# Buffer counts of the query and key stack rings in the attention phase

A Trainium2 kernel in Tile, reviewed for correctness before it was run.

## The reference

~~~python
import numpy as np
import jax
import jax.numpy as jnp
def _softmax(x, axis=-1):
    return jax.nn.softmax(x, axis=axis)
def _gelu(x):
    return jax.nn.gelu(x, approximate=True)
def _silu(x):
    return jax.nn.silu(x)
def _sigmoid(x):
    return jax.nn.sigmoid(x)
def _layernorm(x, axis=-1, eps=1e-05):
    m = jnp.mean(x, axis=axis, keepdims=True)
    v = jnp.var(x, axis=axis, keepdims=True)
    return (x - m) / jnp.sqrt(v + eps)
def _scatter_add(tgt, idx, src, axis=0):
    return tgt.at[idx].add(src)
def _segment_sum(src, seg, n):
    return jax.ops.segment_sum(src, seg, n)
kernel_name = 'mk_sandwich_d1_jaxref_r4_c457a6'
def setup_inputs(seed: int=0):
    np.random.seed(seed)
    _w = jnp.asarray
    def _L0_attn_setup():
        import jax, jax.numpy as jnp
        import numpy as np
        B, T, C, H = (2, 512, 256, 16)
        R = 32
        LORA_SCALE = 0.5
        HD = C // H
        def lora_linear(x, w, b, la, lb):
            return x @ w.T + b + LORA_SCALE * (x @ la.T @ lb.T)
        key = jax.random.key(seed)
        ks = jax.random.split(key, 8)
        std = 0.02
        return {'x': jax.random.normal(ks[0], (B, T, C), jnp.float32), 'w_attn': jax.random.normal(ks[1], (3 * C, C), jnp.float32) * std, 'b_attn': jnp.zeros((3 * C,), jnp.float32), 'la_attn': jax.random.normal(ks[2], (R, C), jnp.float32) * std, 'lb_attn': jax.random.normal(ks[3], (3 * C, R), jnp.float32) * std, 'w_proj': jax.random.normal(ks[4], (C, C), jnp.float32) * std, 'b_proj': jnp.zeros((C,), jnp.float32), 'la_proj': jax.random.normal(ks[5], (R, C), jnp.float32) * std, 'lb_proj': jax.random.normal(ks[6], (C, R), jnp.float32) * std}
    _L0_attn_in = _L0_attn_setup()
    def _L0_ffn_setup():
        import jax, jax.numpy as jnp
        import numpy as np
        GROUP = 16
        EPS = 1e-05
        def _dequant(q, scale):
            w = q.astype(jnp.float32) / 7.5 - 1.0
            return w * jnp.repeat(scale, GROUP, axis=1)
        def _qlora_linear(x, q, scale, bias, la, lb):
            w = _dequant(q, scale)
            base = jnp.einsum('btd,od->bto', x, w) + bias
            lora = jnp.einsum('btr,or->bto', jnp.einsum('btd,rd->btr', x, la), lb)
            return base + lora
        def _layernorm(x, g, b):
            mu = jnp.mean(x, axis=-1, keepdims=True)
            var = jnp.mean(jnp.square(x - mu), axis=-1, keepdims=True)
            return (x - mu) * jax.lax.rsqrt(var + EPS) * g + b
        key = jax.random.key(seed)
        ks = jax.random.split(key, 6)
        D, R, B, T = (256, 32, 8, 1024)
        x = jax.random.normal(ks[0], (B, T, D), dtype=jnp.float32)
        qweights = jax.random.randint(ks[1], (6, D, D), 0, 16, dtype=jnp.int32)
        scales = jax.random.uniform(ks[2], (6, D, D // GROUP), dtype=jnp.float32)
        biases = jax.random.normal(ks[3], (6, D), dtype=jnp.float32) * 0.02
        lora_a = jax.random.normal(ks[4], (6, R, D), dtype=jnp.float32) * 0.02
        lora_b = jax.random.normal(ks[5], (6, D, R), dtype=jnp.float32) * 0.02
        ln_gamma = jnp.ones((3, D), dtype=jnp.float32)
        ln_beta = jnp.zeros((3, D), dtype=jnp.float32)
        return {'x': x, 'qweights': qweights, 'scales': scales, 'biases': biases, 'lora_a': lora_a, 'lora_b': lora_b, 'ln_gamma': ln_gamma, 'ln_beta': ln_beta}
    _L0_ffn_in = _L0_ffn_setup()
    _d = {'L0_attn_x': _L0_attn_in['x'], 'L0_attn_w_attn': _L0_attn_in['w_attn'], 'L0_attn_b_attn': _L0_attn_in['b_attn'], 'L0_attn_la_attn': _L0_attn_in['la_attn'], 'L0_attn_lb_attn': _L0_attn_in['lb_attn'], 'L0_attn_w_proj': _L0_attn_in['w_proj'], 'L0_attn_b_proj': _L0_attn_in['b_proj'], 'L0_attn_la_proj': _L0_attn_in['la_proj'], 'L0_attn_lb_proj': _L0_attn_in['lb_proj'], 'L0_ffn_qweights': _L0_ffn_in['qweights'], 'L0_ffn_scales': _L0_ffn_in['scales'], 'L0_ffn_biases': _L0_ffn_in['biases'], 'L0_ffn_lora_a': _L0_ffn_in['lora_a'], 'L0_ffn_lora_b': _L0_ffn_in['lora_b'], 'L0_ffn_ln_gamma': _L0_ffn_in['ln_gamma'], 'L0_ffn_ln_beta': _L0_ffn_in['ln_beta']}
    _x0 = _d['L0_attn_x']
    _d['L0_attn_x'] = jax.random.normal(jax.random.fold_in(jax.random.key(seed), 1), (1, 4096, 256), dtype=_x0.dtype)
    del _x0
    return _d
def reference(L0_attn_x, L0_attn_w_attn, L0_attn_b_attn, L0_attn_la_attn, L0_attn_lb_attn, L0_attn_w_proj, L0_attn_b_proj, L0_attn_la_proj, L0_attn_lb_proj, L0_ffn_qweights, L0_ffn_scales, L0_ffn_biases, L0_ffn_lora_a, L0_ffn_lora_b, L0_ffn_ln_gamma, L0_ffn_ln_beta):
    def _L0_attn_ref(x, w_attn, b_attn, la_attn, lb_attn, w_proj, b_proj, la_proj, lb_proj):
        import jax, jax.numpy as jnp
        import numpy as np
        B, T, C, H = (2, 512, 256, 16)
        R = 32
        LORA_SCALE = 0.5
        HD = C // H
        def lora_linear(x, w, b, la, lb):
            return x @ w.T + b + LORA_SCALE * (x @ la.T @ lb.T)
        Bsz, Tlen, Cdim = x.shape
        qkv = lora_linear(x, w_attn, b_attn, la_attn, lb_attn)
        q, k, v = jnp.split(qkv, 3, axis=2)
        rs = lambda t: t.reshape(Bsz, Tlen, H, HD).transpose(0, 2, 1, 3)
        q, k, v = (rs(q), rs(k), rs(v))
        att = jnp.einsum('bhqd,bhkd->bhqk', q, k) * (1.0 / np.sqrt(HD))
        causal = jnp.tril(jnp.ones((Tlen, Tlen), dtype=bool))
        att = jnp.where(causal[None, None], att, -jnp.inf)
        att = jax.nn.softmax(att, axis=-1)
        y = jnp.einsum('bhqk,bhkd->bhqd', att, v)
        y = y.transpose(0, 2, 1, 3).reshape(Bsz, Tlen, Cdim)
        return lora_linear(y, w_proj, b_proj, la_proj, lb_proj)
    def _L0_ffn_ref(x, qweights, scales, biases, lora_a, lora_b, ln_gamma, ln_beta):
        import jax, jax.numpy as jnp
        import numpy as np
        GROUP = 16
        EPS = 1e-05
        def _dequant(q, scale):
            w = q.astype(jnp.float32) / 7.5 - 1.0
            return w * jnp.repeat(scale, GROUP, axis=1)
        def _qlora_linear(x, q, scale, bias, la, lb):
            w = _dequant(q, scale)
            base = jnp.einsum('btd,od->bto', x, w) + bias
            lora = jnp.einsum('btr,or->bto', jnp.einsum('btd,rd->btr', x, la), lb)
            return base + lora
        def _layernorm(x, g, b):
            mu = jnp.mean(x, axis=-1, keepdims=True)
            var = jnp.mean(jnp.square(x - mu), axis=-1, keepdims=True)
            return (x - mu) * jax.lax.rsqrt(var + EPS) * g + b
        h = x
        for blk in range(3):
            i0, i1 = (2 * blk, 2 * blk + 1)
            y = _qlora_linear(h, qweights[i0], scales[i0], biases[i0], lora_a[i0], lora_b[i0])
            y = _layernorm(y, ln_gamma[blk], ln_beta[blk])
            y = jax.nn.gelu(y, approximate=False)
            y = _qlora_linear(y, qweights[i1], scales[i1], biases[i1], lora_a[i1], lora_b[i1])
            h = y + h
        return h
    x = L0_attn_x
    x = x + _layernorm(_L0_attn_ref(_layernorm(x, axis=-1), L0_attn_w_attn, L0_attn_b_attn, L0_attn_la_attn, L0_attn_lb_attn, L0_attn_w_proj, L0_attn_b_proj, L0_attn_la_proj, L0_attn_lb_proj), axis=-1)
    x = x + _layernorm(_L0_ffn_ref(_layernorm(x, axis=-1), L0_ffn_qweights, L0_ffn_scales, L0_ffn_biases, L0_ffn_lora_a, L0_ffn_lora_b, L0_ffn_ln_gamma, L0_ffn_ln_beta), axis=-1)
    return x
_drawn_inputs = setup_inputs
def setup_inputs(seed=0):
    import zlib
    import numpy as np
    out = dict(_drawn_inputs(seed))
    spreads = {'L0_attn_b_attn': (0.0, 0.1),
     'L0_attn_b_proj': (0.0, 0.1),
     'L0_ffn_ln_gamma': (1.0, 0.2),
     'L0_ffn_ln_beta': (0.0, 0.1)}
    factors = {'L0_attn_la_attn': 8.0,
     'L0_attn_lb_attn': 8.0,
     'L0_attn_la_proj': 5.097,
     'L0_attn_lb_proj': 4.716,
     'L0_ffn_biases': 8.0,
     'L0_ffn_lora_a': 7.484,
     'L0_ffn_lora_b': 7.568}
    for name, (base, spread) in spreads.items():
        noise = np.random.default_rng([zlib.crc32(name.encode()), seed]).standard_normal(out[name].shape)
        drawn = base * np.exp(spread * noise) if base else spread * noise
        out[name] = jnp.asarray(drawn.astype(out[name].dtype))
    for name, factor in factors.items():
        out[name] = (out[name] * factor).astype(out[name].dtype)
    return out
~~~

## The kernel before

This version passed the check below.

~~~python
from contextlib import ExitStack
from functools import partial
from itertools import chain, islice
import concourse.bass as bass
import concourse.tile as tile
from concourse import mybir
from concourse._compat import with_exitstack
from concourse.bass import ds, ts
from concourse.masks import make_identity
F32 = mybir.dt.float32
I32 = mybir.dt.int32
F32R = mybir.dt.float32r
AF = mybir.ActivationFunctionType
ALU = mybir.AluOpType
AX = mybir.AxisListType
PSUM = bass.MemoryType.PSUM
DRAM = bass.MemoryType.DRAM
P = 128
NEG = -3.0e38
EPS = 1e-5
LEAD = 6
ORDER = (
    "1010451027632103021012342016023107234120431023750340511327470715263445610463206271753523"
    "640572046752142556701463746522157315674523603146543657363745465766775467"
)
@with_exitstack
def tile_layer(
    ctx: ExitStack,
    tc: tile.TileContext,
    x: bass.AP,
    w_attn_t: bass.AP,
    b_attn: bass.AP,
    la_attn: bass.AP,
    lb_attn_t: bass.AP,
    w_proj_t: bass.AP,
    b_proj: bass.AP,
    la_proj: bass.AP,
    lb_proj_t: bass.AP,
    qweights: bass.AP,
    scales: bass.AP,
    biases: bass.AP,
    lora_a: bass.AP,
    lora_b_t: bass.AP,
    ln_gamma: bass.AP,
    ln_beta: bass.AP,
    out: bass.AP,
):
    nc = tc.nc
    T, C = x.shape
    H, HD, R = 16, 16, 32
    G = H // 4
    CH = 512
    NT = CH // P
    NCH = T // CH
    NC = C // P
    NB = ln_gamma.shape[0]
    GS = C // scales.shape[2]
    VW = HD + 1
    LORA_SCALE = 0.5
    SM_SCALE = 1.0 / 4.0
    const = ctx.enter_context(tc.tile_pool(name="const", bufs=1))
    small = ctx.enter_context(tc.tile_pool(name="small", bufs=3))
    dram = ctx.enter_context(tc.tile_pool(name="dram", bufs=1, space=DRAM))
    first = ctx.enter_context(ExitStack())
    def until_phase_two(name, **where):
        return first.enter_context(tc.tile_pool(name=name, reuse_waits="tile", **where))
    prepared = until_phase_two("prepared", bufs=2)
    work = until_phase_two("work", bufs=2)
    kv = until_phase_two("kv", bufs=1)
    stacks = until_phase_two("stacks", bufs=2)
    ps_m = until_phase_two("ps_m", bufs=3, space=PSUM)
    ps_sc = until_phase_two("ps_sc", bufs=2, space=PSUM)
    ps_av = until_phase_two("ps_av", bufs=1, space=PSUM)
    def misc(name="misc"):
        return ps_m.tile([P, 512], F32, tag="one", name=name)
    def stage(shape, dtype=F32):
        return work.tile(shape, dtype, tag="stage", name="stage", bufs=3)
    ident = const.tile([P, P], F32, name="ident")
    make_identity(nc, ident)
    mask = const.tile([P, CH], F32, name="mask")
    nc.gpsimd.memset(mask, 0.0)
    nc.gpsimd.affine_select(
        out=mask[:, ds(CH - P, P)],
        in_=mask[:, ds(CH - P, P)],
        pattern=[[-1, P]],
        compare_op=ALU.is_ge,
        fill=NEG,
        base=0,
        channel_multiplier=1,
    )
    neg_half = const.tile([P, NT], F32, name="neg_half")
    nc.gpsimd.memset(neg_half, -0.5)
    maxima = [const.tile([P, NT, 2, HD * 4], F32, name=f"maxima{i}") for i in range(2)]
    for t in maxima:
        nc.gpsimd.memset(t, 0.0)
    ones = const.tile([P, 2, P], F32R, name="ones")
    xs = {}
    def load_x(ch):
        xs[ch] = prepared.tile([P, NT, C], F32, tag="x", name="x_sb")
        nc.sync.dma_start(xs[ch], x[ts(ch, CH), :].rearrange("(t p) c -> p t c", p=P))
    load_x(0)
    la_a = work.tile([R, 2, C], F32, tag="y", name="la_a", bufs=2)
    lb_a = prepared.tile([R, 4 * C], F32, tag="tok", name="lb_a")
    w_qkv = const.tile([P, NC, 3 * C], F32, name="w_qkv")
    w_p = const.tile([P, NC, C], F32, name="w_p")
    raws = [stage([P, NC, C]) for _ in range(4)]
    def load_weight(i, queue):
        src = w_proj_t if i == 3 else w_attn_t[:, ts(i, C)]
        queue.dma_start(raws[i], src.rearrange("(c p) o -> p c o", p=P))
    def fold(i, cs=range(NC)):
        for c in cs:
            ps = misc()[:, :C]
            nc.tensor.matmul(
                ps,
                lhsT=la_a[:, i // 3, ts(c, P)],
                rhs=lb_a[:, ts(i, C)],
                start=True,
                stop=True,
            )
            dst = w_p[:, c, :] if i == 3 else w_qkv[:, c, ts(i, C)]
            nc.vector.tensor_tensor(dst, ps, raws[i][:, c, :], ALU.add)
    nc.scalar.dma_start(la_a[:, 0, :], la_attn)
    nc.scalar.dma_start(lb_a[:, 0 : 3 * C], lb_attn_t)
    load_weight(0, nc.scalar)
    load_weight(1, nc.scalar)
    b_row = work.tile([1, 2 * C], F32, tag="o", name="b_row", bufs=2)
    nc.sync.dma_start(b_row, b_attn[0 : 2 * C].rearrange("(a o) -> a o", a=1))
    load_weight(2, nc.sync)
    load_x(1)
    nc.vector.tensor_scalar(la_a[:, 0, :], la_a[:, 0, :], LORA_SCALE, None, ALU.mult)
    where = const.tile([P, 2], F32, name="where")
    b_all = const.tile([P, 8], F32, name="b_all")
    b_qk, b_stack = b_all[:, :4], b_all[:, 4:]
    is_low = const.tile([P, 2], F32, name="is_low")
    b_low = const.tile([P, 4], F32, name="b_low")
    w_stack = work.tile([P, NC, 2, 2 * P], F32, tag="p", name="w_stack", bufs=5)
    b_four = work.tile([1, 4 * P], F32, tag="o", name="b_four", bufs=2)
    def four_times(engine, dst, src):
        engine.tensor_copy(
            dst.rearrange("p (h r d) -> p h r d", r=4, d=HD),
            src.rearrange("p (h r d) -> p h r d", r=1, d=HD).to_broadcast(
                [dst.shape[0], 4, 4, HD]
            ),
        )
    def stack_weights(i):
        for c in range(NC):
            four_times(nc.gpsimd, w_stack[:, c, i, :], w_qkv[:, c, ds(i * C, 4 * HD)])
    def small_constants():
        for i in range(2):
            four_times(nc.vector, b_four[:, ts(i, 2 * P)], b_row[:, ds(i * C, 4 * HD)])
        ps = misc()
        for i in range(4):
            nc.tensor.matmul(
                ps[:, i : i + 1],
                lhsT=b_row[:, ts(i, P)],
                rhs=ident[0:1, 0:1],
                start=True,
                stop=True,
            )
            nc.tensor.matmul(
                ps[:, 4 + i : 5 + i],
                lhsT=b_four[:, ts(i, P)],
                rhs=ident[0:1, 0:1],
                start=True,
                stop=True,
            )
        nc.vector.tensor_copy(b_all, ps[:, :8])
        rows = ident.rearrange("p (i m n d) -> p i m n d", m=2, n=2, d=HD)
        nc.vector.tensor_reduce(is_low[:, 0:1], rows[:, :, 1], AX.XYZ, ALU.add)
        nc.vector.tensor_reduce(is_low[:, 1:2], rows[:, :, :, 1], AX.XYZ, ALU.add)
        nc.vector.tensor_tensor(
            b_low.rearrange("p (i q) -> p i q", q=2),
            b_stack.rearrange("p (i q) -> p i q", q=2),
            is_low.rearrange("p (i q) -> p i q", q=1).to_broadcast([P, 2, 2]),
            ALU.mult,
        )
        picks = ident.rearrange("p (i q) -> p i q", i=2)
        for p in range(2):
            nc.vector.tensor_reduce(
                where[:, p : p + 1], picks[:, :, ds(2 * p, 2)], AX.XY, ALU.add
            )
        nc.vector.tensor_copy(
            ones, where.rearrange("p (a b) -> p a b", b=1).to_broadcast([P, 2, P])
        )
    b_p = const.tile([P, 1, C], F32, name="b_p")
    f_vecs = const.tile([P, NC, 3 * NB], F32, name="f_vecs")
    def for_phase_two():
        nc.sync.dma_start(la_a[:, 1, :], la_proj)
        nc.sync.dma_start(lb_a[:, 3 * C :], lb_proj_t)
        load_weight(3, nc.sync)
        nc.sync.dma_start(b_p[:, 0, :], b_proj.partition_broadcast(P))
        b_v = small.tile([P, NC, 1], F32, tag="b_v", name="b_v", bufs=1)
        nc.sync.dma_start(b_v[:, :, 0], b_attn[ds(2 * C, C)].rearrange("(c p) -> p c", p=P))
        f_rows = const.tile([3 * NB, C], F32, name="f_rows")
        nc.sync.dma_start(f_rows[0:NB, :], ln_gamma)
        nc.sync.dma_start(f_rows[NB : 2 * NB, :], ln_beta)
        for b in range(NB):
            nc.sync.dma_start(
                f_rows[2 * NB + b : 2 * NB + b + 1, :], biases[2 * b + 1 : 2 * b + 2, :]
            )
        yield
        nc.vector.tensor_scalar(la_a[:, 1, :], la_a[:, 1, :], LORA_SCALE, None, ALU.mult)
        for c in range(NC):
            fold(3, [c])
            yield
        rows = work.tile([P, NC, P], F32, tag="o", name="rows", bufs=2)
        nc.vector.tensor_copy(rows, b_v.to_broadcast([P, NC, P]))
        ps = misc()[:, :C]
        for c in range(NC):
            nc.tensor.matmul(
                ps, lhsT=rows[:, c, :], rhs=w_p[:, c, :], start=c == 0, stop=c == NC - 1
            )
        nc.vector.tensor_tensor(b_p[:, 0, :], b_p[:, 0, :], ps, ALU.add)
        yield
        ps = misc()
        for c in range(NC):
            nc.tensor.transpose(
                ps[:, ts(c, 3 * NB)], f_rows[:, ts(c, P)], ident[: 3 * NB, : 3 * NB]
            )
        nc.vector.tensor_copy(f_vecs.rearrange("p c n -> p (c n)"), ps[:, : NC * 3 * NB])
        yield
    w_f = [const.tile([P, NC, C], F32, name=f"w_f{i}") for i in range(2 * NB)]
    def ffn_weight(i):
        raw = stage([P, NC, C], I32)
        nc.sync.dma_start(raw, qweights[i].rearrange("(c p) d -> p c d", p=P))
        sc = small.tile([P, NC * C // GS, 1], F32, tag="sc", name="sc", bufs=2)
        for c in range(NC):
            n = C // GS
            nc.sync.dma_start(sc[:, ts(c, n), 0], scales[i, ts(c, P), :])
        lab = work.tile([R, 2, C], F32, tag="y", name="lab", bufs=2)
        nc.sync.dma_start(lab[:, 0, :], lora_a[i])
        nc.sync.dma_start(lab[:, 1, :], lora_b_t[i])
        yield
        w = stage([P, NC * C // GS, GS])
        nc.gpsimd.tensor_scalar(
            w.rearrange("p g e -> p (g e)"),
            raw.rearrange("p c d -> p (c d)"),
            1.0 / 7.5,
            -1.0,
            ALU.mult,
            ALU.add,
        )
        nc.gpsimd.tensor_tensor(w, w, sc.to_broadcast([P, NC * C // GS, GS]), ALU.mult)
        wv = w.rearrange("p (c g) e -> p c (g e)", c=NC)
        yield
        for c in range(NC):
            ps = misc()[:, :C]
            nc.tensor.matmul(
                ps, lhsT=lab[:, 0, ts(c, P)], rhs=lab[:, 1, :], start=True, stop=False
            )
            for o in range(NC):
                nc.tensor.matmul(
                    ps[:, ts(o, P)],
                    lhsT=wv[:, o, ts(c, P)],
                    rhs=ident,
                    start=False,
                    stop=o == NC - 1,
                )
            nc.scalar.copy(w_f[i][:, c, :], ps)
            yield
    def row_stats(mv, src, tiles=range(NT)):
        for t in tiles:
            st = small.tile([P, 6], F32, tag="st", name="st", bufs=4)
            nc.vector.bn_stats(st, src[:, t, :])
            nc.vector.bn_aggr(mv[:, t, :], st)
    def row_scales(mv, rstd, shift):
        nc.gpsimd.tensor_scalar(shift, mv[:, :, 1], EPS, None, ALU.add)
        nc.gpsimd.tensor_tensor(rstd, shift, neg_half, ALU.pow)
        nc.gpsimd.tensor_tensor(shift, mv[:, :, 0], rstd, ALU.mult)
        nc.gpsimd.tensor_scalar(shift, shift, -1.0, None, ALU.mult)
    def scaled(dst, src, rstd, shift, tiles=range(NT)):
        for t in tiles:
            nc.scalar.activation(
                dst[:, t, :],
                src[:, t, :],
                AF.Identity,
                bias=shift[:, t : t + 1],
                scale=rstd[:, t : t + 1],
            )
    def to_features(src, c):
        ps = misc()
        for t in range(NT):
            nc.tensor.transpose(ps[:, ts(t, P)], src[:, t, ts(c, P)], ident)
        return ps
    def tok():
        return prepared.tile([P, NT, C], F32, tag="tok", name="tok")
    vs, ys = {}, {}
    kds, qds, qss, kss = {}, {}, {}, {}
    def project(xnT, f, i, dst):
        halves = [
            prepared.tile([P, CH], F32R, tag=f"half{n}", name=f"half{n}", bufs=4) for n in range(2)
        ]
        ps = misc()
        for c in range(NC):
            nc.tensor.matmul(
                ps,
                lhsT=w_qkv[:, c, ds(i * C + f * P, P)],
                rhs=xnT[:, c, :],
                start=c == 0,
                stop=c == NC - 1,
            )
        bias = b_qk[:, 2 * i + f : 2 * i + f + 1]
        nc.scalar.activation(halves[0], ps, AF.Identity, bias=bias, scale=1.0)
        nc.vector.scalar_tensor_tensor(
            halves[1],
            ps,
            bias,
            halves[0].bitcast(F32),
            ALU.add,
            ALU.subtract,
        )
        rows = dst.rearrange("(h r d) t -> r h d t", r=4, d=HD)[:, ds(f * P // HD, P // HD)]
        for r in range(4):
            half = halves[r % 2 if i else r // 2]
            nc.sync.dma_start(rows[r].bitcast(F32), half.bitcast(F32))
    def stack(xnT, i, pair, t):
        ps = misc()
        for c in range(NC):
            nc.tensor.matmul(
                ps,
                lhsT=w_stack[:, c, i, ts(pair, P)],
                rhs=xnT[:, c, :],
                start=c == 0,
                stop=c == NC - 1,
            )
        dst = t[:, pair, :]
        at = 2 * i + pair
        nc.scalar.activation(
            dst, ps, AF.Identity, bias=b_low[:, at : at + 1], scale=is_low[:, i : i + 1]
        )
        nc.vector.scalar_tensor_tensor(
            dst,
            ps,
            b_stack[:, at : at + 1],
            dst.bitcast(F32),
            ALU.add,
            ALU.subtract,
        )
    def fetch(tag, src, g, bufs):
        t = stacks.tile([P, 2, CH], F32R, tag=tag, name=tag, bufs=bufs)
        nc.sync.dma_start(
            t.bitcast(F32), src.rearrange("(g p r) t -> g r p t", g=G, p=2)[g].bitcast(F32)
        )
        return t
    def prep(ch):
        mv = small.tile([P, NT, 2], F32, tag="mv", name="mv")
        rstd, shift = (small.tile([P, NT], F32, tag=n, name=n) for n in ("rstd", "shift"))
        pieces = [range(0, NT, 2), range(1, NT, 2)]
        for tiles in pieces:
            row_stats(mv, xs[ch], tiles)
            yield
        row_scales(mv, rstd, shift)
        xn = tok()
        for tiles in pieces:
            scaled(xn, xs[ch], rstd, shift, tiles)
            yield
        if ch and ch + 1 < NCH:
            load_x(ch + 1)
        xnT = prepared.tile([P, NC, CH], F32, tag="xnT", name="xnT")
        for c in range(NC):
            nc.scalar.copy(xnT[:, c, :], to_features(xn, c))
            yield
        qds[ch] = dram.tile([4 * C, CH], F32R, tag="qd", name="qd", bufs=3)
        kds[ch] = dram.tile([4 * C, CH], F32R, name=f"kd{ch}")
        vs[ch] = kv.tile([P, NT, H * VW + HD], F32, name=f"v{ch}")
        for f in range(NC):
            for i in range(2):
                project(xnT, f, i, (qds, kds)[i][ch])
                yield
            if ch == f == 0:
                qss[0, 0], k0 = (
                    stacks.tile([P, 2, CH], F32R, tag=tag, name=tag, bufs=bufs)
                    for tag, bufs in (("qs", 3), ("ks", 11))
                )
                kss[0, 0] = {0: k0}
                qss[0, 1], kss[0, 1] = fetch("qs", qds[0], 1, 3), {0: fetch("ks", kds[0], 1, 11)}
                for pair in range(2):
                    for i in range(2):
                        stack(xnT, i, pair, k0 if i else qss[0, 0])
                        yield
        v = vs[ch]
        heads = v[:, :, : H * VW].rearrange("p t (h e) -> p t h e", e=VW)
        nc.gpsimd.memset(heads[:, :, :, HD : HD + 1], 1.0)
        nc.gpsimd.memset(v[:, :, H * VW :], 0.0)
        for t0 in range(0, NT, 2):
            ps = misc().rearrange("p (t o) -> p t o", t=2)
            for i in range(2):
                for c in range(NC):
                    nc.tensor.matmul(
                        ps[:, i, :],
                        lhsT=xnT[:, c, ts(t0 + i, P)],
                        rhs=w_qkv[:, c, 2 * C :],
                        start=c == 0,
                        stop=c == NC - 1,
                    )
            nc.scalar.copy(
                heads[:, t0 : t0 + 2, :, 0:HD], ps.rearrange("p t (h d) -> p t h d", d=HD)
            )
            yield
    mss = {}
    groups = [(ch, g) for ch in range(NCH) for g in range(G)]
    def stacks_of(ch, g, kc):
        if (ch, g) not in qss:
            qss[ch, g], kss[ch, g] = fetch("qs", qds[ch], g, 3), {}
        if kc not in kss[ch, g]:
            kss[ch, g][kc] = fetch("ks", kds[kc], g, 11)
    def maxima_of(ch, g):
        stacks_of(ch, g, ch)
        qs, ks = qss[ch, g], kss[ch, g]
        parts = small.tile([P, NT, 4, NCH], F32, tag="parts", name="parts", bufs=2)
        own = [(ch, [(3, pair, 0, CH)]) for pair in range(2)]
        own += [(ch, [(2, pair, 0, 3 * P), (0, pair, 3 * P, P)]) for pair in range(2)]
        own += [(ch, [(1, pair, 2 * P * pair, 2 * P) for pair in range(2)])]
        uses = [
            (kc, [(t, pair, 0, CH)]) for kc in range(ch) for t in range(NT) for pair in range(2)
        ]
        every = len(uses) // len(own) + 1
        for i, use in enumerate(own):
            uses.insert(i * every, use)
        for n, (kc, use) in enumerate(uses):
            stacks_of(ch, g, kc)
            if kc + 1 < ch:
                stacks_of(ch, g, kc + 1)
            elif kc + 1 == ch and (ch, g) != groups[-1] or not ch:
                following = groups[ch * G + g + 1]
                stacks_of(*following, following[0])
            pss = [misc("sc_max") for _ in range(2)]
            for t, pair, at, w in use:
                for i in range(2):
                    rows = ds(64 * i, 64)
                    nc.tensor.matmul(
                        pss[i][:, ds(at, w)],
                        lhsT=qs[rows, pair, ts(t, P)],
                        rhs=ks[kc][rows, pair, :w],
                        start=True,
                        stop=True,
                    )
            for i, ps in enumerate(pss):
                for t, pair, at, w in use:
                    part = parts[:, t, 2 * pair + i, kc : kc + 1]
                    if kc < ch:
                        nc.vector.tensor_reduce(part, ps, AX.X, ALU.max)
                        continue
                    masked = small.tile([P, CH], F32, tag="masked", name="masked", bufs=1)
                    nc.vector.tensor_tensor_reduce(
                        out=masked[:, :w],
                        in0=ps[:, ds(at, w)],
                        in1=mask[:, CH - w :],
                        scale=1.0,
                        scalar=NEG,
                        op0=ALU.add,
                        op1=ALU.max,
                        accum_out=part,
                    )
            if n < len(uses) - 1:
                yield
        top = small.tile([P, NT, 4], F32, tag="top", name="top", bufs=2)
        nc.vector.tensor_reduce(
            top.rearrange("p t j -> p (t j)"),
            parts.rearrange("p t j k -> p (t j) k")[:, :, : ch + 1],
            AX.X,
            ALU.max,
            negate=True,
        )
        m = maxima[(ch * G + g) % 2]
        high, low = (m[:, :, :, ds(n, 2, 2)].rearrange("p t i q -> p t q i") for n in range(2))
        top = top.rearrange("p t (q i) -> p t q i", i=2)
        nc.vector.tensor_copy(high.bitcast(F32R), top)
        nc.vector.tensor_tensor(low, top, high, ALU.subtract)
        yield
    def spread_maxima(ch, g):
        m = maxima[(ch * G + g) % 2]
        ps = misc()
        for t in range(NT):
            nc.tensor.transpose(
                ps[:, ts(t, P)], m[:, t, :, :].rearrange("p i e -> p (i e)"), ident
            )
        ms = work.tile([P, CH], F32R, tag="ms", name="ms", bufs=2)
        nc.scalar.copy(ms, ps)
        mss[ch, g] = ms
    avs, outs, yds = {}, {}, {}
    def uses_of(ch):
        own = NT * ch
        uses = [[(own, pair, 0)] for pair in range(2)]
        uses += [[(own + 1, pair, 0), (own + 3, pair, 3 * P)] for pair in range(2)]
        uses += [[(own + 2, pair, 2 * P * pair) for pair in range(2)]]
        return uses + [[(kt, pair, 0)] for kt in range(own) for pair in range(2)]
    def pieces_of(ch):
        own = NT * ch
        return [[own], [own + 1, own + 3], [own + 2], *([kt] for kt in range(own))]
    def first_query(ch, kt):
        return max(0, kt - NT * ch) * P
    found = {}
    def scores(ch, g, use):
        qs, ks, ms = qss[ch, g], kss[ch, g], mss[ch, g]
        ps = ps_sc.tile([P, 2, 512], F32, tag="sc", name="sc_exp")
        for kt, pair, at in use:
            c0 = first_query(ch, kt)
            for i in range(2):
                rows = ds(64 * i, 64)
                nc.tensor.matmul(
                    ps[:, i, ds(at, CH - c0)],
                    lhsT=ks[kt // NT][rows, pair, ts(kt % NT, P)],
                    rhs=qs[rows, pair, c0:],
                    start=True,
                    stop=False,
                )
            for i in range(2):
                rows = ds(64 * i, 64)
                nc.tensor.matmul(
                    ps[:, i, ds(at, CH - c0)],
                    lhsT=ones[rows, pair, :],
                    rhs=ms[rows, c0:],
                    start=False,
                    stop=True,
                )
        pr = work.tile([P, 2, CH], F32, tag="p", name="probs", bufs=5)
        nc.scalar.activation(pr, ps, AF.Exp, scale=SM_SCALE)
        for kt, pair, at in use:
            if kt >= NT * ch:
                nc.gpsimd.affine_select(
                    out=pr[:, :, ds(at, P)],
                    in_=pr[:, :, ds(at, P)],
                    pattern=[[0, 2], [1, P]],
                    compare_op=ALU.is_ge,
                    fill=0.0,
                    base=0,
                    channel_multiplier=-1,
                )
            found[ch, g, kt, pair] = pr, at - first_query(ch, kt)
    def values(ch, g, piece):
        pieces = pieces_of(ch)
        if piece == 0:
            avs[ch, g] = ps_av.tile([P, CH], F32, tag="av", name="av")
        av = avs[ch, g]
        for kt in pieces[piece]:
            c0 = first_query(ch, kt)
            for j in range(4):
                pr, shift = found[ch, g, kt, j // 2]
                nc.tensor.matmul(
                    av[ts(j, 32), c0:],
                    lhsT=vs[kt // NT][:, kt % NT, ds((4 * g + j) * VW, 32)],
                    rhs=pr[:, j % 2, c0 + shift : CH + shift],
                    start=piece == 0,
                    stop=piece == len(pieces) - 1,
                )
        if piece == len(pieces) - 1:
            o = outs[ch, g] = work.tile([P, CH], F32, tag="o", name="o", bufs=2)
            nc.scalar.copy(o, avs.pop((ch, g)))
    def finish(ch, g):
        o = outs.pop((ch, g))
        ps = misc()
        for t in range(NT):
            nc.tensor.transpose(ps[:, ts(t, P)], o[:, ts(t, P)], ident)
        rows = ps.rearrange("p (t j e) -> p t j e", t=NT, e=32)
        rden = small.tile([P, NT, 4, 1], F32, tag="rden", name="rden", bufs=2)
        nc.vector.reciprocal(rden, rows[:, :, :, HD : HD + 1])
        if g == 0:
            ys[ch] = work.tile([P, NT, C], F32, tag="y", name="y", bufs=2)
        nc.vector.tensor_tensor(
            ys[ch][:, :, ts(g, 4 * HD)].rearrange("p t (j d) -> p t j d", d=HD),
            rows[:, :, :, 0:HD],
            rden.to_broadcast([P, NT, 4, HD]),
            ALU.mult,
        )
        if g == G - 1:
            yds[ch] = dram.tile([P, NT, C], F32, name=f"yd{ch}")
            nc.sync.dma_start(yds[ch], ys.pop(ch))
    def tail(ch, kept, work, psum, b_f1):
        def banks():
            return psum.tile([P, 2, 512], F32, tag="ps", name="ps")
        def tok():
            return work.tile([P, NT, C], F32, tag="u", name="u", bufs=10)
        def features(src):
            ps = banks()
            for c in range(NC):
                for t in range(NT):
                    nc.tensor.transpose(ps[:, c, ts(t, P)], src[:, t, ts(c, P)], ident)
            return ps
        def linear(srcT, w):
            ps = banks().rearrange("p b (t o) -> p (b t) o", t=2)
            for t in range(NT):
                for c in range(NC):
                    nc.tensor.matmul(
                        ps[:, t, :],
                        lhsT=srcT[:, c, ts(t, P)],
                        rhs=w[:, c, :],
                        start=c == 0,
                        stop=c == NC - 1,
                    )
            return ps
        def norm_of(src, shift="shift"):
            mv = kept.tile([P, NT, 2], F32, tag="mv", name="mv")
            rstd, shift = (
                kept.tile([P, NT], F32, tag=name, name=name) for name in ("rstd", shift)
            )
            row_stats(mv, src)
            row_scales(mv, rstd, shift)
            return rstd, shift
        y = work.tile([P, NT, C], F32, tag="y", name="y", bufs=NCH)
        nc.gpsimd.dma_start(y, yds[ch])
        xt = kept.tile([P, NT, C], F32, tag="xt", name="xt")
        nc.sync.dma_start(xt, x[ts(ch, CH), :].rearrange("(t p) c -> p t c", p=P))
        yield
        yT = work.tile([P, NC, CH], F32, tag="fm", name="fm", bufs=7)
        nc.scalar.copy(yT, features(y))
        yield
        a = tok()
        nc.vector.tensor_tensor(a, linear(yT, w_p), b_p.to_broadcast([P, NT, C]), ALU.add)
        rstd, shift_a = norm_of(a, "shift_a")
        yield
        for t in range(NT):
            nc.vector.scalar_tensor_tensor(
                xt[:, t, :], a[:, t, :], rstd[:, t : t + 1], xt[:, t, :], ALU.mult, ALU.add
            )
        rstd, shift = norm_of(xt)
        yield
        h = tok()
        scaled(h, xt, rstd, shift)
        yield
        hT = kept.tile([P, NC, CH], F32, tag="hT", name="hT")
        nc.scalar.copy(hT, features(h))
        yield
        for b in range(NB):
            u = tok()
            nc.vector.tensor_tensor(
                u,
                linear(hT, w_f[2 * b]),
                b_f1[:, b : b + 1, :].to_broadcast([P, NT, C]),
                ALU.add,
            )
            rstd, shift = norm_of(u)
            yield
            scaled(u, u, rstd, shift)
            yield
            gT = work.tile([P, NC, CH], F32, tag="fm", name="fm", bufs=7)
            ps = features(u)
            for c in range(NC):
                nc.scalar.activation(
                    gT[:, c, :],
                    ps[:, c, :],
                    AF.Gelu,
                    bias=f_vecs[:, c, NB + b : NB + b + 1],
                    scale=f_vecs[:, c, b : b + 1],
                )
            yield
            ps = banks()
            for o in range(NC):
                for c in range(NC):
                    nc.tensor.matmul(
                        ps[:, o, :],
                        lhsT=w_f[2 * b + 1][:, c, ts(o, P)],
                        rhs=gT[:, c, :],
                        start=c == 0,
                        stop=c == NC - 1,
                    )
            for o in range(NC):
                nc.vector.scalar_tensor_tensor(
                    hT[:, o, :],
                    ps[:, o, :],
                    f_vecs[:, o, 2 * NB + b : 2 * NB + b + 1],
                    hT[:, o, :],
                    ALU.add,
                    ALU.add,
                )
            yield
        ps = banks().rearrange("p b (t c) -> p (b t) c", t=2)
        for t in range(NT):
            for c in range(NC):
                nc.tensor.transpose(ps[:, t, ts(c, P)], hT[:, c, ts(t, P)], ident)
        rstd, shift = norm_of(ps)
        nc.gpsimd.tensor_tensor(shift, shift, shift_a, ALU.add)
        yield
        z = tok()
        scaled(z, ps, rstd, shift)
        yield
        nc.vector.tensor_tensor(z, z, xt, ALU.add)
        nc.sync.dma_start(out[ts(ch, CH), :].rearrange("(t p) c -> p t c", p=P), z)
    def run(steps):
        for _ in steps:
            pass
    def steps_of(steps, count):
        for _ in range(count):
            next(steps, None)
    begin = [0]
    for ch, _ in groups:
        begin.append(begin[-1] + len(uses_of(ch)))
    dues = []
    for n, (ch, g) in enumerate(groups):
        since, until = (
            max(0, begin[i] - (LEAD if i > G else LEAD // 2)) if i >= 0 else 0 for i in (n - 1, n)
        )
        steps = len(uses_of(ch))
        dues += [since + i * (until - since) // steps for i in range(steps)]
    stream = chain.from_iterable(maxima_of(*group) for group in groups)
    computing = ("PE", "DVE", "Activation", "Pool")
    computing = {getattr(mybir.EngineType, e) for e in computing}
    with tc.manual_schedule(engines=computing):
        made = 0
        def maxima_until(use, between=iter(())):
            nonlocal made
            while made < len(dues) and dues[made] <= use:
                next(stream)
                made += 1
                for step in islice(between, 1):
                    step()
        own, following, late = prep(0), prep(1), for_phase_two()
        small_constants()
        steps_of(own, 2)
        for i in range(2):
            fold(i)
        steps_of(own, 2)
        for i in range(2):
            stack_weights(i)
        steps_of(own, 2)
        steps_of(following, 2)
        steps_of(own, 1)
        steps_of(following, 1)
        steps_of(own, 1)
        steps_of(following, 1)
        steps_of(own, 4)
        for i, _ in enumerate(uses_of(0)):
            next(stream)
            made += 1
            if i:
                steps_of(own, 1)
            else:
                fold(2)
        steps_of(late, 1)
        spread_maxima(0, 0)
        others, count, done, until = iter(()), 0, 0, 1
        def others_of(ch):
            others, count, until = iter(()), 0, (G - 1) * len(uses_of(ch)) - 2 * LEAD
            if ch == 0:
                two_on, weights = prep(2), ffn_weight(0)
                next(weights)
                apart = [following, following, following, following, late, following, late]
                apart += [following, late, *[following] * 2, late, *[two_on] * 6]
                apart += [two_on, weights, two_on, weights, two_on, weights, *[two_on] * 3]
                return (next(s, None) for s in apart), len(apart), G * len(uses_of(ch))
            if ch + 2 < NCH:
                others, count = chain(others, prep(ch + 2)), count + 12
            if ch < 2 * NB:
                weights = ffn_weight(ch)
                next(weights)
                others, count = chain(others, weights), count + 3
            return others, count, until
        every = [(n, i) for n, group in enumerate(groups) for i in range(len(uses_of(group[0])))]
        behind = []
        for turn in range(0, len(every), 2):
            ready = len(behind)
            for n, i in every[turn : turn + 2]:
                ch, g = groups[n]
                uses = uses_of(ch)
                scores(ch, g, uses[i])
                for piece, kts in enumerate(pieces_of(ch)):
                    last = max(j for j, use in enumerate(uses) if any(k[0] in kts for k in use))
                    if last == i:
                        behind.append((ch, g, piece))
            taken = []
            for n, i in every[turn : turn + 2]:
                ch, g = groups[n]
                size = len(uses_of(ch))
                if g == i == 0:
                    others, count, until = others_of(ch)
                    done = 0
                if i == 3 and n:
                    taken.append(partial(finish, *groups[n - 1]))
                if i == max(3, size - 3) and n + 1 < len(groups):
                    taken.append(partial(spread_maxima, *groups[n + 1]))
                if i != 3 and i != size - 3:
                    now = count * min(g * size + i + 1, until) // until - done
                    done += now
                    taken += [partial(next, others, None)] * now
            more = iter([step for step in taken[1:] if step.args[0] is others])
            maxima_until(turn, more)
            for step in taken[:1]:
                step()
            for piece in behind[:ready]:
                values(*piece)
            del behind[:ready]
            maxima_until(turn + 1, more)
            for step in more:
                step()
            for step in taken[1:]:
                if step.args[0] is not others:
                    step()
        for piece in behind:
            values(*piece)
        finish(*groups[-1])
    first.close()
    def of_phase_two(name, **where):
        return ctx.enter_context(tc.tile_pool(name=name, reuse_waits="tile", **where))
    work = of_phase_two("turned", bufs=4)
    kept = of_phase_two("kept", bufs=NCH)
    psum = of_phase_two("ps", bufs=4, space=PSUM)
    b_f1 = kept.tile([P, NB, C], F32, name="b_f1", bufs=1)
    for b in range(NB):
        nc.sync.dma_start(b_f1[:, b, :], biases[2 * b].partition_broadcast(P))
    steps = [tail(ch, kept, work, psum, b_f1) for ch in range(NCH)]
    run(next(s) for s in steps)
    with tc.manual_schedule(engines=computing):
        for ch in ORDER:
            next(steps[int(ch)], None)
_SHAPE = (1, 4096, 256)
def kernel(**inputs):
    import concourse.bacc as bacc
    import numpy as np
    from concourse.bass_utils import run_bass_kernel_spmd
    a = {k.split("_", 2)[2]: np.asarray(v) for k, v in inputs.items()}
    given = {
        "x": a["x"].reshape(_SHAPE[1:]),
        "w_attn_t": a["w_attn"].T,
        "b_attn": a["b_attn"],
        "la_attn": a["la_attn"],
        "lb_attn_t": a["lb_attn"].T,
        "w_proj_t": a["w_proj"].T,
        "b_proj": a["b_proj"],
        "la_proj": a["la_proj"],
        "lb_proj_t": a["lb_proj"].T,
        "qweights": a["qweights"],
        "scales": a["scales"],
        "biases": a["biases"],
        "lora_a": a["lora_a"],
        "lora_b_t": a["lora_b"].transpose(0, 2, 1),
        "ln_gamma": a["ln_gamma"],
        "ln_beta": a["ln_beta"],
    }
    nc = bacc.Bacc("TRN2", target_bir_lowering=False, num_devices=1)
    arrays, args = {}, []
    for name, v in given.items():
        v = np.ascontiguousarray(v)
        arrays[f"in_{name}_dram"] = v
        args.append(
            nc.dram_tensor(
                f"in_{name}_dram", v.shape, mybir.dt.from_np(v.dtype), kind="ExternalInput"
            ).ap()
        )
    args.append(nc.dram_tensor("out_dram", _SHAPE[1:], F32, kind="ExternalOutput").ap())
    with tile.TileContext(nc) as tc:
        tile_layer(tc, *args)
    r = run_bass_kernel_spmd(nc, [arrays], core_ids=[0])
    return r.results[0]["out_dram"].reshape(_SHAPE)
~~~

## The change

The attention phase reads its queries and keys from stacked tiles, `qs` and `ks`, that are fetched from DRAM ahead of the maxima pass and kept until the exponential pass has used them. The change gives the query ring a fourth slot so that the next group's queries can be fetched earlier. It takes that slot from the key ring, which goes from eleven to ten. Each slot is 4 KiB per partition, so the pool's size stays the same.

~~~diff
--- before.py
+++ after.py
@@ -369,12 +369,12 @@
                 yield
             if ch == f == 0:
                 qss[0, 0], k0 = (
                     stacks.tile([P, 2, CH], F32R, tag=tag, name=tag, bufs=bufs)
-                    for tag, bufs in (("qs", 3), ("ks", 11))
+                    for tag, bufs in (("qs", 4), ("ks", 10))
                 )
                 kss[0, 0] = {0: k0}
-                qss[0, 1], kss[0, 1] = fetch("qs", qds[0], 1, 3), {0: fetch("ks", kds[0], 1, 11)}
+                qss[0, 1], kss[0, 1] = fetch("qs", qds[0], 1, 4), {0: fetch("ks", kds[0], 1, 10)}
                 for pair in range(2):
                     for i in range(2):
                         stack(xnT, i, pair, k0 if i else qss[0, 0])
                         yield
@@ -400,11 +400,11 @@
     mss = {}
     groups = [(ch, g) for ch in range(NCH) for g in range(G)]
     def stacks_of(ch, g, kc):
         if (ch, g) not in qss:
-            qss[ch, g], kss[ch, g] = fetch("qs", qds[ch], g, 3), {}
+            qss[ch, g], kss[ch, g] = fetch("qs", qds[ch], g, 4), {}
         if kc not in kss[ch, g]:
-            kss[ch, g][kc] = fetch("ks", kds[kc], g, 11)
+            kss[ch, g][kc] = fetch("ks", kds[kc], g, 10)
     def maxima_of(ch, g):
         stacks_of(ch, g, ch)
         qs, ks = qss[ch, g], kss[ch, g]
         parts = small.tile([P, NT, 4, NCH], F32, tag="parts", name="parts", bufs=2)
~~~

## The check

The check is the build for the chip, then a run in the instruction-level simulator with its race detector on. The run must end, and the outputs must be finite and agree with the reference within bounds. The ways it can end:

A. it passes
B. a data race: two accesses to the same memory (SBUF, PSUM or DRAM) that nothing orders, a PSUM bank conflict among them
C. a semaphore race: a wait that different increments can meet, or an increment or clear that is not ordered with a wait and can change what the wait sees
D. deadlock or hang: instructions wait on each other for ever, whether the build finds the cycle, the simulator stops, or the run times out
E. NaN or inf turns up in an output or on the way
F. wrong values: finite, but they differ from the reference by more than the check allows
G. a read of memory that was never written or still holds another tile's data, or an access out of bounds
H. the build refuses the kernel: no space, an operand or instruction that the hardware rules do not allow, or a check of the builder such as low-precision accumulation
I. the chip stops the program with an error

## The review, before the run

**What moves.** Only the `bufs` values of the tags `qs` and `ks` change, and they change at every call: the paired `stacks.tile`, the two `fetch` calls in `prep`, and both calls in `stacks_of`. Fourteen slots remain fourteen, so SBUF space is unaffected. Shapes, dtypes, arithmetic, PSUM tags and the DRAM tiles `qd`/`kd` are untouched. Tile still derives the waits.

**Query ring.** At the start of a group's maxima, three query tiles are live: the group finishing its scores, the group about to start them, and the group whose maxima begin. Four slots are enough.

**Key ring.** A `ks` tile lives from its fetch, through its group's maxima, to its last use in `scores`. Compute engines sit under `tc.manual_schedule(engines=computing)`, so PE follows code order. A tile's first PE read must therefore not need a slot that only a later PE instruction frees.

Both passes have 5 + 8·ch uses per group. In `scores`, own keys occupy uses 0 to 4, and block kc occupies uses 5+8kc to 12+8kc. From group 6 on, the maxima of group n start at `begin[n-1] - LEAD`, with LEAD = 6. They therefore begin while group n-2 (its last key block) still has scores to run and group n-1 has not started any.

Take group (7,1):
- `begin` for (7,0) is 4·(5+13+21+29+37+45+53) = 812.
- The span is 61 for 61 steps, so maxima step i is due at 806 + i.
- Step 0 reads the own block. Step 1, due at 807, is the first read of `ks[0]`: with `every` = 56//5+1 = 12, own uses sit at positions 0, 12, 24, 36 and 48.

In turn 806, PE issues scores 806 and 807, then `maxima_until(806)`, some values, and `maxima_until(807)`. At that last point these key tiles are live:
- (6,3): block 5. Scores 808 to 811 are uses 49 to 52, kt 22 and 23, so they still read it. That is 1 tile.
- (7,0): blocks 0 to 7. Its maxima are complete and its scores start at 812. That is 8 tiles.
- (7,1): the own block, already read at step 0 and needed again. That is 1 tile.
- (7,1): block 0, needed now. That is 1 tile.

The total is 11. Eleven slots fit exactly; ten do not. The fetch of (7,1) block 0 waits for a release. The earliest possible release is (6,3) block 5, which follows score 811, but that score is behind the maxima matmul in PE order, and the matmul waits for the fetch. This is a cycle.

Prefetching on the sync queue cannot help, because no slot exists to prefetch into. Fourth-slot slack in `qs` cannot help either, since tags do not share slots.

**Smaller chunks.** At the same point in chunk 6 the count is 1+7+2 = 10, which fits. Group (7,0) also peaks at 10: 1+7+2 at its start, then 10 each time a further block is first read. The cycle appears first at (7,1), and the 11-tile count recurs at (7,2) and (7,3).

**Safe elsewhere.** PSUM use is unchanged: three `one`, two double-bank `sc` and one `av` come to eight banks. The `dues` count still equals the generator's yields. The first group's `qs`/`k0` are fully written by `stack` on both pairs. No uninitialised read or numeric change is introduced.

**Least trusted place.** `kss[ch, g][kc] = fetch("ks", kds[kc], g, 10)` against `begin[i] - (LEAD if i > G else LEAD // 2)`. Only a PE order looser than code order would save it.

A 7%, B 0.5%, C 0.5%, D 90%, E 0.3%, F 0.4%, G 0.5%, H 0.6%, I 0.2%.

Forecast: D.

## The result

The version deadlocked.

~~~text
DeadlockException: Deadlock detected!
Tile qs_18043 (needed by I-18044, InstDMACopy from kernel.py::341) is waiting for a slot of tag 'qs' (without tag= or offset=, a tile's tag is its name) of pool 'stacks' (bufs=4); all of that tag's slots are held by qs_14194, qs_15075, qs_16024, qs_17025.
Tile ks_16161 (needed by I-16162, InstDMACopy from kernel.py::341) is waiting for a slot of tag 'ks' (without tag= or offset=, a tile's tag is its name) of pool 'stacks' (bufs=10); all of that tag's slots are held by ks_14935, ks_15077, ks_15212, ks_15214, ks_15347, ks_15508, ks_15644, ks_15752, ks_15888, ks_16026.
If the tiles on a line above must be live at the same time, raise bufs= for their tag or give some of them another tag.
  line 840, in kernel: with tile.TileContext(nc) as tc:
~~~

## Why

**The lines.** The fault is the key ring at ten slots: `for tag, bufs in (("qs", 4), ("ks", 10))`, `fetch("ks", kds[0], 1, 10)` and `fetch("ks", kds[kc], g, 10)`. The kernel needs eleven key tiles at once in chunk 7.

**Which tiles the message names.** This count takes tile numbers to rise in code order.

- `stacks_of` makes a group's `qs` and own `ks` together. The pairs `qs_15075`/`ks_15077` and `qs_16024`/`ks_16026` therefore open two successive groups.
- At its first earlier block, `maxima_of` fetches block 0 and block 1 together, which gives `ks_15212` and `ks_15214`. It then fetches one block ahead each time: 15347, 15508, 15644, 15752 and 15888.
- That makes seven earlier blocks, 0 to 6, before the next group's pair. So the group of `qs_15075` lies in chunk 7.
- Three later `qs` tiles follow it (16024, 17025, 18043), and a chunk has four groups. It is therefore (7,0), and `qs_14194` belongs to (6,3).
- `ks_14935` comes just before the (7,0) pair, so it is the last block that (6,3) fetched, block 5.
- `ks_16161` follows `ks_16026` by 135, as `ks_15212` follows `ks_15077`. It is block 0 of (7,1).

The ten holders are thus one tile of (6,3), eight of (7,0) and the own block of (7,1).

**The order.**

1. `begin` of (7,0) is 812 and LEAD is 6, so maxima step i of (7,1) is due at 806 + i.
2. Step 1 is the first read of block 0. It is issued in turn 806 by `maxima_until(turn + 1, more)`, after scores 806 and 807.
3. Scores 808 to 811 come in the next two turns. They are uses 49 to 52 of (6,3), that is kt 22 and 23, and they read block 5.
4. The (7,0) blocks are needed by scores from 812 on, and the own block of (7,1) later still.

In PE code order, the matmul that needs `ks_16161` therefore stands before the last reader of every one of the ten holders. `tc.manual_schedule(engines=computing)` keeps PE in that order. The fetch waits for a release, the release waits for later PE work, and that work stands behind the matmul that waits for the fetch.

**The `qs` line is a bystander.** In code, the fetch of `qs_18043` is made during the maxima of (7,2), long after score 811, the last reader of `qs_14194`. It waits only because PE is stuck. No earlier PE instruction needs it, so it forms no cycle of its own. The sync engine is not in `computing`. This fits the fourth slot having gone to `qs_17025`, whose fetch stands later in code than that of `ks_16161`.

**Repair.** No repaired version is shown after this one. The smallest change is to put the `ks` count back to 11 at its three places. With `qs` also back to 3, that is the version before the change, which passed. It cures the cycle: block 0 of (7,1) takes the eleventh slot, PE reaches score 811, and block 5 is released.

Keeping `qs` at 4 with `ks` at 11 is not run. It needs one more 4 KiB slot per partition, and whether that fits is not shown. The `qs` numbers have nothing to do with the cycle.

**Not settled.** The message names waiting DMAs and holders but not the PE instructions. The PE half of the cycle comes from the code.

## On a chip

The build finds the cycle, so no program reaches a chip. If the same order were written out with semaphores, PE and the sync queue would wait on each other for ever; the Trainium skill, "Debugging Trainium Hangs", lists an unsatisfiable set of semaphore waits as a cause of hangs. The cycle itself rests on the code and the tool's message; no chip run is shown.

## The review in hindsight

The forecast was right, and the cause was named to the tile. The deciding step was the count at one point in PE order: "At that last point these key tiles are live", giving 1 + 8 + 1 + 1 = 11 against ten slots. The ten holders in the message, counted out by their spacing, are that list without the waiter.

Two further steps made the count conclusive. The review worked out from `dues` that step 1 of (7,1) is issued at 807, and from `uses_of` that scores 808 to 811 still read block 5. It then placed the waiter before the holder's last reader in code order.

It also said that slack in `qs` could not help because tags do not share slots. The message has a `qs` line as well, but that wait does not contradict "Four slots are enough": it is an early fetch stalled behind the stuck PE.

## What to carry to other kernels

When slots move from one tag to another, count the live tiles of the tag that shrinks at its worst point, here in the largest trip of the loop; an unchanged total says nothing about deadlock, since each tag has its own slots. Where a lookahead pass and a trailing pass share tiles on an engine held to code order, list the tiles of that tag, already fetched, that the trailing pass has yet to read when the lookahead pass first touches a new one. If that list, counting only the tiles whose fetch stands in code before that of the new one, plus the new tile exceeds `bufs`, the build deadlocks. In the message, separate the waiter whose reader stands before the holder's last reader from waiters that are merely early.
